# A change to a kernel

A Trainium2 kernel in raw Bass for eight cores. Each change is traced through the code before it is run; then its result is given, and at the end why.

## The inputs

From the reference program:

~~~python
kernel_name = 'mk_seq_preln_d1_jaxref_1024_809a32'
def setup_inputs(seed: int = 0):
    np.random.seed(seed)
    _w = jnp.asarray
    def _L0_attn_setup():
        import jax, jax.numpy as jnp
        import numpy as np
        B, T, D, H = (2, 2048, 1024, 16)
        Dh = D // H
        def _rope(q, k):
            t = q.shape[2]
            dh = q.shape[3]
            inv_freq = 1.0 / 10000.0 ** (jnp.arange(0, dh, 2, dtype=jnp.float32) / dh)
            pos = jnp.arange(t, dtype=jnp.float32)
            freqs = pos[:, None] * inv_freq[None, :]
            sin = jnp.sin(freqs)[None, None]
            cos = jnp.cos(freqs)[None, None]
            def rot(x):
                xe, xo = (x[..., ::2], x[..., 1::2])
                re = xe * cos - xo * sin
                ro = xe * sin + xo * cos
                return jnp.stack([re, ro], axis=-1).reshape(x.shape)
            return (rot(q), rot(k))
        key = jax.random.key(seed)
        k1, k2, k3 = jax.random.split(key, 3)
        s = 1.0 / np.sqrt(D)
        return {'x': jax.random.normal(k1, (B, T, D), dtype=jnp.float32), 'w_qkv': jax.random.normal(k2, (3 * D, D), dtype=jnp.float32) * s, 'b_qkv': jnp.zeros((3 * D,), dtype=jnp.float32), 'w_out': jax.random.normal(k3, (D, D), dtype=jnp.float32) * s, 'b_out': jnp.zeros((D,), dtype=jnp.float32)}
    _L0_attn_in = _L0_attn_setup()
    def _L0_ffn_setup():
        import jax, jax.numpy as jnp
        import numpy as np
        OUT_FEATURES = 512
        IN_FEATURES = 512
        def _unfold_tt(G1, G2):
            W = jnp.einsum('abcd,cefg->abefdg', G1, G2)
            return W.reshape(OUT_FEATURES, IN_FEATURES)
        key = jax.random.key(seed)
        ks = jax.random.split(key, 5)
        std = np.sqrt(2.0 / IN_FEATURES).astype(np.float32)
        x = jax.random.normal(ks[0], (8, 4096, 2 * IN_FEATURES), dtype=jnp.float32)
        G1_R = jax.random.uniform(ks[1], (1, 32, 4, 32), jnp.float32, -std, std)
        G2_R = jax.random.uniform(ks[2], (4, 16, 1, 16), jnp.float32, -std, std)
        G1_I = jax.random.uniform(ks[3], (1, 32, 4, 32), jnp.float32, -std, std)
        G2_I = jax.random.uniform(ks[4], (4, 16, 1, 16), jnp.float32, -std, std)
        bias_real = jnp.zeros((OUT_FEATURES,), jnp.float32)
        bias_imag = jnp.zeros((OUT_FEATURES,), jnp.float32)
        return {'x': x, 'G1_R': G1_R, 'G2_R': G2_R, 'G1_I': G1_I, 'G2_I': G2_I, 'bias_real': bias_real, 'bias_imag': bias_imag}
    _L0_ffn_in = _L0_ffn_setup()
    _d = {
        "L0_attn_x": _L0_attn_in["x"],
        "L0_attn_w_qkv": _L0_attn_in["w_qkv"],
        "L0_attn_b_qkv": _L0_attn_in["b_qkv"],
        "L0_attn_w_out": _L0_attn_in["w_out"],
        "L0_attn_b_out": _L0_attn_in["b_out"],
        "L0_ffn_G1_R": _L0_ffn_in["G1_R"],
        "L0_ffn_G2_R": _L0_ffn_in["G2_R"],
        "L0_ffn_G1_I": _L0_ffn_in["G1_I"],
        "L0_ffn_G2_I": _L0_ffn_in["G2_I"],
        "L0_ffn_bias_real": _L0_ffn_in["bias_real"],
        "L0_ffn_bias_imag": _L0_ffn_in["bias_imag"],
    }
    _x0 = _d["L0_attn_x"]
    _d["L0_attn_x"] = jax.random.normal(jax.random.fold_in(jax.random.key(seed), 1), (16, 2048, 1024), dtype=_x0.dtype)
    del _x0
    return _d
~~~

## The kernel

This version passes the check below. Parts that the changes do not touch are left out, as marked.

~~~python
import numpy as np
import contextlib
import ml_dtypes
import concourse.bass as bass
import concourse.mybir as mybir
from concourse.bass_utils import run_bass_kernel_spmd
F32 = mybir.dt.float32
BF16 = mybir.dt.bfloat16
AF = mybir.ActivationFunctionType
ALU = mybir.AluOpType
AX = mybir.AxisListType
NCORES = 8
D = 1024
DH = 64
NFREQ = 32
SPW = 512
# ... lines 17 to 23 stand in the diff
    r = 0
    for base in (0, D):
        for jb in range(4):
            for eo in (0, 1):
                for hm in range(4):
                    for i in range(NFREQ):
                        perm[r] = base + 64 * (4 * jb + hm) + 2 * i + eo
                        r += 1
    return perm
def _theta_tables(T):
# ... lines 34 to 37 left out
    for shift in (0.0, np.pi / 2):
        red = np.mod(th + shift + np.pi, 2 * np.pi) - np.pi
        hi = np.clip(red.astype(np.float32), -3.1415925, 3.1415925)
        out.append(np.tile(hi, (4, 1)))
    return out
def _host_consts(T):
    c = {}
    c["ident"] = np.eye(128, dtype=np.float32).astype(ml_dtypes.bfloat16)
    c["posmask"] = (np.triu(np.ones((128, 128), np.float32), k=1) * MASKED
# ... lines 47 to 51 left out
def _beats(NB, TT):
    out = []
    for b in range(NB):
        for g in range(4):
            for tt in range(TT):
                nh = 4 if tt < 4 else 2 if tt < 8 else 1
                for h0 in range(0, 4, nh):
                    out.append((b, g, tt, h0, nh))
    return out
def _slot_parts(beat, i):
    b, g, tt, h0, nh = beat
    nk = 128 * (tt + 1)
    if nh == 4:
        return [(2 * i, 0, nk, 0), (2 * i + 1, 0, nk, SPW)]
    if nh == 2:
        return [(h0 + i, 0, nk, 0)]
    return [(h0, 0, 1024, 0)] if i == 0 else [(h0, 1024, nk - 1024, 0)]
class Plan:
    def __init__(self, NB, TT):
        self.NB, self.TT = NB, TT
        self.beats = beats = _beats(NB, TT)
        self.N = N = len(beats)
        self.first, self.last = {}, {}
        for k, (b, g, tt, h0, nh) in enumerate(beats):
# ... lines 76 to 88 stand in the diff
        jobs = []
        where = {}
        def job(key, nominal, deadline, cost, *needs):
            jobs.append((nominal, deadline, cost, key, needs))
        def start(s):
            return self.first[s // 4, s % 4, 0] if s < 4 * NB else N
        def span_jobs(s, sp, nq, nv, dq, dv):
            b, g = s // 4, s % 4
            x = [(("XT", b, t), 1.5) for t in range(4 * sp, 4 * sp + 4)]
            for m in "QK":
                u = 8 * s + 2 * sp + (m == "K")
                for eo in range(2):
                    before = [(("F", u - 1, 1), 2.0)] if eo == 0 and u > 0 else []
                    if eo == 1:
                        before = [(("F", u, 0), 0)]
                    job(("F", u, eo), nq, dq - (3.5 if m == "Q" else 0), 1.75, *x, *before)
            for h in range(2):
                job(("V", s, sp, h), nv, dv, 1.75, *x)
        big = 10 ** 6
        for s in range(4 * NB):
            b, g = s // 4, s % 4
            s0, sn = start(s), start(s + 1)
            if s == 0:
                for t in range(4):
                    job(("XT", 0, t), -60, -50, 0.7)
                span_jobs(0, 0, -50, -50, -40, -40)
                for t in range(4, 8):
                    job(("XT", 0, t), -40, -30, 0.7)
                span_jobs(0, 1, -30, -2, -8, 2)
                for t in range(8, 12):
                    job(("XT", 0, t), -6, 2, 0.7)
# ... lines 120 to 129 left out
            if g == 3 and b + 1 < NB:
                for t in range(TT):
                    last = ("F", 8 * s + 2 * (t // 4) + 1, 1)
# ... lines 133 to 136 left out
            if g == 3:
                for t in range(TT):
# ... lines 139 to 143 left out
                    job(("X2", b, t), nom + 2.5, dl + 4, 0.7, (("OP", b, t, 1), 3.0),
# ... lines 145 to 148 left out
        jobs.sort(key=lambda j: j[0])
        self.fills = []
        self.at = at = {}
        self.pos = pos = where
        self.xorder = []
        self.lorder = []
        free = []
        credit = 0.0
        left = list(jobs)
        def put(k, half, key):
            at.setdefault((k, half), []).append(len(self.fills))
            pos[key] = k + 0.5 * half
            self.fills.append(key)
        def eligible(key, needs, now):
            if any(n not in pos or pos[n] + lag > now for n, lag in needs):
                return False
            if key[0] in ("XT", "OP") and (key[0] == "XT" or key[3] == 0):
                n = len(self.xorder)
                if n >= NX and (free[n - NX] is None or free[n - NX] + 2.0 > now):
                    return False
            if key[0] in ("XT", "X2") and len(self.lorder) >= NH:
                return pos[self.lorder[-NH]] + 2.0 <= now and pos[self.lorder[-1]] + 0.5 <= now
            return True
        def placed(k, half, key):
            put(k, half, key)
# ... lines 174 to 180 stand in the diff
            if key[0] == "FF" and key[3] == 1:
                free[self.xorder.index(("OP",) + key[1:3])] = now + 2.5
            if key[0] in ("XT", "X2"):
                self.lorder.append(key[:3])
        k = -64
        while left or k < N + LAG + 1:
            for half in range(2):
                now = k + 0.5 * half
                if 0 <= k < N:
                    b, g, tt, h0, nh = beats[k]
                    cols = 128 * (tt + 1) * nh
                    T = 1.4 * max(2.2, cols / 960 + 0.155 * 2 + 0.6, cols / 1200 + 0.19 * nh + 0.5)
# ... lines 193 to 196 left out
                if half == 0 and 0 <= q < N and (beats[q][4] != 1 or beats[q][3] % 2):
                    put(k, 0, ("PV", q))
                    b, g, tt, h0, nh = beats[q]
                    credit -= (tt + 1) * max(nh, 2) * 0.06
                credit = min(credit, 2.5)
                for turn in range(2 - len(at.get((k, half), [])) if 0 <= k < N else 99):
                    ready = [j for j in left if j[0] <= now and eligible(j[3], j[4], now)]
                    late = sorted((j for j in ready if j[1] <= now), key=lambda j: j[1])
# ... lines 205 to 212 left out
        self.K0 = min(kk for kk, _ in at) - 6
        self.K1 = k + 8
        for b in range(1, NB):
            for t in range(TT):
                assert pos["OP", b - 1, t, 1] < self.first[b, 0, t] + LAG, (b, t)
        for s in range(4 * NB):
            for sp in range(4):
                k0 = self.first[s // 4, s % 4, 4 * sp]
                assert pos["F", 8 * s + 2 * sp + 1, 1] <= k0 - 4.5 or s + sp == 0, (s, sp)
                assert pos["V", s, sp, 1] < k0 + LAG, (s, sp)
        self.num = {key: j for j, key in enumerate(self.fills)}
        self.nth = {}
        count = {}
        kind = {"F": "qe", "V": "ve", "XT": "xt", "X2": "xt", "OP": "x2", "FF": "y",
                "PV": "n", "BO": "bo"}
        for key in self.fills:
            c = kind[key[0]]
            count[c] = count.get(c, 0) + 1
            self.nth[key] = count[c]
        self.pv_of = {}
        for key in self.fills:
            if key[0] == "PV":
                q = key[1]
                self.pv_of[q] = key
                if beats[q][4] == 1:
                    self.pv_of[q - 1] = key
# ... lines 239 to 245 stand in the diff
                p = k + 0.5 * half
                if key[0] in ("F", "V", "XT", "X2"):
                    self.act.setdefault((k, half), []).append(key)
                if key[0] in ("OP", "FF", "PV", "BO"):
                    self.dve.setdefault((k, half), []).append(key)
                if key[0] == "XT":
                    n = self.xorder.index(key)
                    st.append((p - 3.5, ("ST",) + key[1:3]))
                    pool.append((p - 6.5, ("LD", n)))
                if key[0] == "OP" and key[3] == 0:
                    n = self.xorder.index(key[:3])
# ... lines 257 to 274 stand in the diff
            sp.append((k + 1.3, ("PT", k)))
        for c in range(8):
            pool.append((6 + 1.5 * c, ("WO", c)))
        pool.append((3, ("FFLD", 0)))
        for i in range(8):
            pool.append((28 + 6 * i, ("UN", i)))
        load = {}
# ... lines 282 to 291 stand in the diff
            load[n] = max(load[n], done.get(n - NX, -999) + 0.01, load.get(n - 1, -999) + 0.001)
        pool = [(load[key[1]] if key[0] == "LD" else p, key) for p, key in pool]
        pool.sort(key=lambda e: e[0])
        sp.sort(key=lambda e: e[0])
        self.pool_order = [key for _, key in pool]
# ... lines 297 to 303 stand in the diff
def build_nc(NB, T):
    TT = T // 128
    NSP = T // SPW
    P = Plan(NB, TT)
    beats, N, EXP, JM = P.beats, P.N, P.EXP, P.JM
    fills, num, nth = P.fills, P.num, P.nth
# ... lines 310 to 326 left out
    def sem(name):
        return es.enter_context(nc.semaphore(name))
    def sb(name, shape, dt=F32):
        return es.enter_context(nc.sbuf_tensor(name, shape, dt))
    with es:
        ident = sb("identS", [128, 128], BF16)
        posmask = sb("maskS", [128, 128], BF16)
        sel = [sb(f"selS{i}", [128, 128], BF16) for i in range(2)]
        biasT = sb("biasT", [128, D], BF16)
        bcols = sb("bcolsS", [128, 16])
        bvcol = sb("bvcolS", [128, 8], BF16)
# ... lines 338 to 344 stand in the diff
        wt = [sb(f"wtS{i}", [128, 2048], BF16) for i in range(2)]
        xT = sb("xT", [128, 8 * T], BF16)
        oT = sb("oT", [128, 8 * T], BF16)
        qS = sb("qS", [128, 4 * 2 * SPW], BF16)
        kS = sb("kS", [128, KR * 2 * SPW], BF16)
        vS = sb("vS", [128, KR * 16 * 65], BF16)
        wS = sb("wS", [128, 8 * 768], BF16)
        pS = [sb(f"pS{i}", [128, T], BF16) for i in range(NP)]
        ptS = [sb(f"ptS{i}", [128, T], BF16) for i in range(NPT)]
        onS = [sb(f"onS{i}", [128, 256], BF16) for i in range(NO)]
        xr = [sb(f"xr{i}", [128, D]) for i in range(NX)]
        xh = [sb(f"xh{i}", [128, D], BF16) for i in range(NH)]
# ... lines 357 to 363 stand in the diff
        un_v = oT32[:, 6656:6720]
        un_p = oT32[:, 6720:7232]
        un_a = oT32[:, 7232:7744]
        bo_f = oT32[0:1, 5120:6144]
        sc = es.enter_context(nc.psum_tensor("sc", [128, 3 * 1024], F32))
        gb = [es.enter_context(nc.psum_tensor(f"gb{i}", [128, SPW], F32)) for i in range(2)]
        s_c, s_b, s_w, s_wo, s_g, s_fl = map(sem, ("s_c", "s_b", "s_w", "s_wo", "s_g", "s_fl"))
        s_th = [sem(f"s_th{s}") for s in range(NSP)]
        s_x = [sem(f"s_xl{i}") for i in range(NX)]
        s_set, s_trig, s_un, s_wt, s_bo = map(
            sem, ("s_set", "s_trig", "s_un", "s_wt", "s_bo"))
        s_s, s_fill = sem("s_s"), sem("s_fill")
        s_qe, s_ve, s_xt, s_n, s_x2, s_y = map(
            sem, ("s_qe", "s_ve", "s_xt", "s_n", "s_x2", "s_y"))
# ... lines 378 to 384 stand in the diff
                 "PV": s_n, "BO": s_bo}
# ... lines 386 to 392 stand in the diff
        store_of = {}
        for key in P.pool_order:
            if key[0] == "OUT":
# ... lines 396 to 401 stand in the diff
                if n > 0:
                    e.wait_ge(s_on[r], 16 * n)
        v4 = vS.ap().rearrange("p (n t h w) -> p n t h w", n=KR, t=4, h=4)
        q3 = qS.ap().rearrange("p (n c f) -> p n c f", n=4, c=2)
        k3 = kS.ap().rearrange("p (n c f) -> p n c f", n=KR, c=2)
        xT3 = xT.ap().rearrange("p (c t) -> p c t", c=8)
        oT3 = oT.ap().rearrange("p (c t) -> p c t", c=8)
        w3 = wS.ap().rearrange("p (c f) -> p c f", c=8)
        wo3 = wo.ap().rearrange("p (c f) -> p c f", c=8)
        def last_fill(s, sp):
            return max([num["F", 8 * s + 2 * sp + 1, 1], num["V", s, sp, 1]])
        block = es.enter_context(nc.Block())
        @block.sync
        def _(e):
            e.dma_start(out=ident.ap(), in_=d_c["ident"]).then_inc(s_c, 16)
            e.dma_start(out=bcols.ap(), in_=d_bcols).then_inc(s_c, 16)
            e.dma_start(out=posmask.ap(), in_=d_c["posmask"]).then_inc(s_c, 16)
# ... lines 419 to 421 left out
            for key in P.sp_order:
                if key[0] == "PT":
                    k = key[1]
                    b, g, tt, h0, nh = beats[k]
                    w = 128 * (tt + 1) * nh
                    e.wait_ge(s_exp, EXP[2 * k + 1])
                    if k >= NPT:
                        e.wait_ge(s_fill, num[P.pv_of[k - NPT]] + 1)
# ... lines 430 to 439 stand in the diff
                        e.wait_ge(s_fill, num["OP", b - 1, tt, 1] + 1)
                    elif g == 2 and tt == 0:
# ... lines 442 to 472 stand in the diff
                b, g, tt, h0, nh = beats[k]
# ... lines 474 to 501 stand in the diff
                if eo == 0:
                    if m == 0 and sp == 0:
                        e.wait_ge(s_w, 128 * (s + 1))
                    e.wait_ge(s_xt, nth["XT", s // 4, 4 * sp + 3])
                c0 = 256 * m + 128 * eo
                for c in range(8):
                    mm = e.matmul(bank[0:128, 0:SPW], w3[:, c, c0:c0 + 128],
                                  xT3[:, c, SPW * sp:SPW * sp + SPW],
                                  start=(c == 0), stop=(c == 7))
                mm.then_inc(s_fill, 1)
            def project_v(j, bank, s, sp, half):
                e.wait_ge(s_w, 128 * (s + 1))
                e.wait_ge(s_xt, nth["XT", s // 4, 4 * sp + 3])
                for t in range(2):
                    tt = 4 * sp + 2 * half + t
                    for c in range(8):
                        mm = e.matmul(bank[0:128, 256 * t:256 * t + 256],
# ... lines 519 to 521 left out
                mm.then_inc(s_fill, 1)
            def turn(j, bank, key):
                n = P.lorder.index(key)
                e.wait_ge(s_xh, n + 1)
                if n == 0:
                    e.wait_ge(s_c, 48)
                for c in range(8):
                    mm = e.transpose(bank.ap().bitcast(BF16)[0:128, 128 * c:128 * c + 128],
                                     xh[n % NH].ap()[:, 128 * c:128 * c + 128],
                                     ident.ap())
                mm.then_inc(s_fill, 1)
            def values(j, bank, q):
                b, g, tt, h0, nh = beats[q]
                s = 4 * b + g
                heads = [(q, h0 + i, (tt + 1) * i) for i in range(nh)]
                if nh == 1:
                    heads = [(q - 1, h0 - 1, 0), (q, h0, 0)]
                e.wait_ge(s_ve, nth["V", s, tt // 4, 1])
                for kq in sorted({kq for kq, _, _ in heads}):
                    e.wait_ge(s_pt[kq % NPT], 16 * (kq // NPT + 1))
                for n, (kq, h, c0) in enumerate(heads):
                    for c in range(tt + 1):
                        mm = e.matmul(bank[0:128, 65 * n:65 * n + 65],
                                      ptS[kq % NPT].ap()[:, 128 * (c0 + c):128 * (c0 + c) + 128],
                                      v4[:, (4 * s + c // 4) % KR, c % 4, h, :],
                                      start=(c == 0), stop=(c == tt))
# ... lines 548 to 554 stand in the diff
                             wo3[:, c, SPW * half:SPW * half + SPW],
                             start=(c == 0), stop=False)
                e.matmul(bank[0:128, 0:SPW], sel[0].ap(),
                         biasT.ap()[:, SPW * half:SPW * half + SPW],
                         start=False, stop=True).then_inc(s_fill, 1)
            def ffn(j, bank, b, tt, half):
                e.wait_ge(s_xt, nth["X2", b, tt])
# ... lines 562 to 568 left out
                e.matmul(bank[0:128, 0:SPW], sel[1].ap(),
                         biasT.ap()[:, SPW * half:SPW * half + SPW],
                         start=False, stop=True).then_inc(s_fill, 1)
            def out_bias(j, bank, half):
                e.wait_ge(s_wo, 128)
                e.wait_ge(s_b, 32)
                for c in range(8):
                    mm = e.matmul(bank[0:1, 0:SPW], bvcol.ap()[:, c:c + 1],
                                  wo3[:, c, SPW * half:SPW * half + SPW],
                                  start=(c == 0), stop=(c == 7))
                mm.then_inc(s_fill, 1)
            def fill_half(k, half):
                for j in P.at.get((k, half), []):
# ... lines 582 to 605 left out
        def _(e):
# ... lines 607 to 617 left out
            e.tensor_scalar(bcols.ap()[:, 0:8], bcols.ap()[:, 0:8], -0.125, None,
                            ALU.mult).then_inc(s_set, 1)
            def minimum(k, i):
                b, g, tt, h0, nh = beats[k]
                sl = 2 * k + i
                m = mn.ap()[:, 8 * (k % 4):8 * (k % 4) + 8]
                e.wait_ge(s_s, sl + 1)
                parts = _slot_parts(beats[k], i)
                if len(parts) == 2:
                    w = parts[0][2]
                    src = sc[0:128, slot(sl):slot(sl) + 1024].rearrange(
                        "p (h f) -> p h f", h=2)[:, :, 0:w]
                    e.tensor_reduce(m[:, 2 * i:2 * i + 2], src, AX.X, ALU.min
                                    ).then_inc(s_min, 1)
                else:
                    w = parts[0][2]
                    e.tensor_reduce(m[:, i:i + 1], sc[0:128, slot(sl):slot(sl) + w],
# ... lines 635 to 658 stand in the diff
            def statistics(key):
# ... lines 660 to 673 stand in the diff
                    nbn += 1
# ... lines 675 to 680 stand in the diff
                xn = P.xorder.index(key[:3])
                x = xr[xn % NX].ap()[:, SPW * half:SPW * half + SPW]
                if half == 0:
                    e.wait_ge(*x_loaded(xn))
                e.wait_ge(s_fill, j + 1)
                e.tensor_tensor(x, x, gb[j % 2][0:128, 0:SPW], ALU.add).then_inc(s_x2, 1)
                if half == 1:
                    statistics(("X2", b, tt))
            def result(key):
                j = num[key]
                b, tt, half = key[1:]
                x = xr[P.xorder.index(("OP", b, tt)) % NX].ap()[:, SPW * half:SPW * half + SPW]
                e.wait_ge(s_fill, j + 1)
                e.tensor_tensor(x, x, gb[j % 2][0:128, 0:SPW], ALU.add).then_inc(s_y, 1)
            def bias_row(key):
                j, half = num[key], key[1]
                e.wait_ge(s_fill, j + 1)
                e.wait_ge(s_g, 16)
                e.wait_ge(s_set, 7)
                e.tensor_tensor(biasT.ap()[0:1, SPW * half:SPW * half + SPW],
                                gb[j % 2][0:1, 0:SPW],
                                bo_f[:, SPW * half:SPW * half + SPW], ALU.add
                                ).then_inc(s_bo, 1)
            def between(k, half):
                for key in P.dve.get((k, half), []):
                    if key[0] == "PV":
# ... lines 707 to 712 stand in the diff
                        result(key)
                    else:
                        bias_row(key)
            for k in range(P.K0, P.K1):
                if 0 <= k < N:
# ... lines 718 to 723 left out
        def _(e):
            def trig(s):
                e.wait_ge(s_th[s], 16)
                e.activation(out=s4.ap()[:, SPW * s:SPW * s + SPW], in_=th[s][:, 0:512],
# ... lines 728 to 730 left out
            def exponentials(k, i):
                b, g, tt, h0, nh = beats[k]
                sl = 2 * k + i
                m = mn.ap()[:, 8 * (k % 4):8 * (k % 4) + 8]
                if i == 0 and k >= NP:
                    e.wait_ge(s_pt[(k - NP) % NPT], 16 * ((k - NP) // NPT + 1))
                if nh > 1:
                    e.wait_ge(s_min, sl + 1)
                elif i == 0:
                    e.wait_ge(s_m, JM[k])
                for h, k0, w, col in _slot_parts(beats[k], i):
                    at = k0 + (h - h0) * 128 * (tt + 1)
                    mc = 2 if nh == 1 else h - h0
                    e.activation(out=pS[k % NP].ap()[:, at:at + w],
                                 in_=sc[0:128, slot(sl) + col:slot(sl) + col + w],
                                 func=AF.Exp, scale=-1.0, bias=m[:, mc:mc + 1]
                                 ).then_inc(s_exp, 1)
            def projected(key):
                j = num[key]
                u, eo = key[1:]
                g, m = u // 8 % 4, u % 2
                e.wait_ge(s_fill, j + 1)
                if u == 0 and eo == 0:
                    e.wait_ge(s_set, 7)
                if eo == 0 and u > 0:
                    e.wait_ge(s_rp, u)
# ... lines 757 to 761 left out
            def valued(key):
                j = num[key]
                s, sp, half = key[1:]
                e.wait_ge(s_fill, j + 1)
                old = s - 1 if sp >= 2 else s - 2
                if old >= 0:
                    e.wait_ge(s_fill, num["PV", P.last[old // 4, old % 4, TT - 1]] + 1)
                e.activation(out=v4[:, (4 * s + sp) % KR, 2 * half:2 * half + 2, :, 0:64],
# ... lines 770 to 772 left out
            def turned(key):
                j = num[key]
# ... lines 775 to 777 left out
                e.wait_ge(s_fill, j + 1)
                if kind == "XT":
                    e.activation(out=xT3[:, :, 128 * tt:128 * tt + 128], in_=src,
                                 func=AF.Copy).then_inc(s_xt, 1)
                else:
                    prev = P.lorder[:P.lorder.index(key)]
                    x2 = [p for p in prev if p[0] == "X2"]
                    if x2:
                        e.wait_ge(s_fill, num[("FF",) + x2[-1][1:] + (1,)] + 1)
                    e.activation(out=x2T.ap()[:, 0:D].rearrange("p (c t) -> p c t", c=8),
                                 in_=src, func=AF.Copy)
                    e.activation(out=x2T.ap()[:, D:D + 512].rearrange(
                        "p (c t) -> p c t", c=4), in_=src[:, 4:8, :],
# ... lines 791 to 797 stand in the diff
                e.wait_ge(s_ln, n + 1)
                e.activation(out=a[:, 14:15], in_=a[:, 14:15], func=AF.Exp, scale=-0.5
                             ).then_inc(s_rstd, 1)
            def between(k, half):
                for key in P.act.get((k, half), []):
                    if key[0] == "RS":
                        deviation(key[1:])
                    elif key[0] == "F":
                        projected(key)
                    elif key[0] == "V":
# ... lines 808 to 812 left out
            for k in range(P.K0, P.K1):
# ... lines 814 to 820 left out
        def _(e):
            nrm = nun = 0
            def load_w(s):
                if s > 0:
                    e.wait_ge(s_fill, last_fill(s - 1, 3) + 1)
# ... lines 826 to 828 left out
            def load_x(n):
                kind, b, tt = P.xorder[n]
                if n >= NX:
                    okind, ob, ott = P.xorder[n - NX]
                    if okind == "XT":
                        e.wait_ge(s_xh, P.lorder.index((okind, ob, ott)) + 1)
                    else:
# ... lines 836 to 871 stand in the diff
                mi, ch = i // 4, i % 4
                if ch == 0:
                    e.wait_ge(s_un, nun)
                    e.dma_start(out=oT32[:, 6144:6720], in_=d_gg[mi]).then_inc(s_fl, 16)
                    e.wait_ge(s_fl, 16 * (mi + 1))
                acc = un_a.rearrange("p (b f) -> p b f", f=16)
                prod = un_p.rearrange("p (b f) -> p b f", f=16)
                for c in range(4):
# ... lines 880 to 884 left out
                    e.tensor_tensor(acc if c == 0 else prod, u, v, ALU.mult).then_inc(s_un, 1)
                    nun += 1
                    if c > 0:
                        e.wait_ge(s_un, nun)
                        e.tensor_tensor(acc, acc, prod, ALU.add).then_inc(s_un, 1)
                        nun += 1
                e.wait_ge(s_un, nun)
                e.tensor_scalar(wt[mi].ap()[:, SPW * ch:SPW * ch + SPW], un_a, 1.0, None,
                                ALU.mult).then_inc(s_un, 1)
# ... lines 894 to 896 left out
            first = [key for key in P.pool_order if key[0] == "LD"][:NX]
            for key in first:
                load_x(key[1])
            load_w(0)
            for key in P.pool_order:
                if key in first:
# ... lines 903 to 910 stand in the diff
                    load_w(key[1])
                elif key[0] == "WO":
                    c = key[1]
                    e.dma_start(out=wo3[:, c, :], in_=d_woutT[128 * c:128 * c + 128, :]
                                ).then_inc(s_wo, 16)
                elif key[0] == "FFLD":
# ... lines 917 to 921 left out
                elif key[0] == "UN":
                    unfold(key[1])
                else:
                    b, tt = key[1:]
                    n = P.xorder.index(("OP", b, tt))
                    e.wait_ge(s_y, nth["FF", b, tt, 1])
                    e.dma_start(out=d_y[b, 128 * tt:128 * tt + 128, :], in_=xr[n % NX].ap()
                                ).then_inc(s_out[n % NX], 16)
            for r in range(NX):
                e.wait_ge(s_out[r], 16 * out_count[r])
    return nc
def kernel(L0_attn_x, L0_attn_w_qkv, L0_attn_b_qkv, L0_attn_w_out, L0_attn_b_out,
# ... lines 934 to 936 left out
    B, T, _ = x.shape
    NB = B // NCORES
# ... lines 939 to 960 left out
        cores.append(np.concatenate([u.reshape(128, 512), v.reshape(128, 64)], axis=1))
# ... lines 962 to 972 left out
~~~

## The check

Each version is built for the chip and then run in the instruction-level simulator with its race detector on. The run must end, and the outputs must be finite and agree with the reference within bounds. A version can fail by a data race, a semaphore race, a deadlock, NaN or inf, wrong values, a read of memory that it has not written, or a refusal by the build. The simulator fills memory that was never written with NaN and refuses most reads of bytes that still belong to an earlier tile.

## Change 1, to the kernel above

~~~diff
--- before.py
+++ after.py
@@ -17,7 +17,7 @@
 EPS = 1e-5
 MASKED = 30000.0
 LAG = 4
-NP, NPT, NX, NO, NH = 3, 5, 3, 3, 2
+NP, NPT, NX, NO, NH, NST = 3, 5, 3, 3, 2, 6
 KR = 6
 def _qk_perm():
     perm = np.zeros(2 * D, dtype=np.int64)
@@ -76,13 +76,22 @@
             self.first.setdefault((b, g, tt), k)
             self.last[b, g, tt] = k
         self.EXP, self.JM = [], []
-        ne = nj = 0
+        self.SLOT, self.PREV = [], []
+        ne = nj = at = 0
+        user = [-1] * 6
         for bt in beats:
             nj += bt[4] == 1
             self.JM.append(nj)
             for i in range(2):
-                ne += len(_slot_parts(bt, i))
+                parts = _slot_parts(bt, i)
+                ne += len(parts)
                 self.EXP.append(ne)
+                need = -(-(parts[-1][3] + parts[-1][2]) // SPW)
+                at = at if at + need <= 6 else 0
+                self.SLOT.append(SPW * at)
+                self.PREV.append(max(user[at:at + need]))
+                user[at:at + need] = [len(self.SLOT) - 1] * need
+                at += need
         self.place()
     def place(self):
         NB, TT, N, beats = self.NB, self.TT, self.N, self.beats
@@ -174,7 +183,7 @@
             now = k + 0.5 * half
             if key[0] == "XT":
                 self.xorder.append(key)
-                free.append(now - 1.0)
+                free.append(now - 0.5)
             if key[0] == "OP" and key[3] == 0:
                 self.xorder.append(key[:3])
                 free.append(None)
@@ -239,7 +248,8 @@
         self.others()
     def others(self):
         self.dve, self.act, self.pool, self.sp = {}, {}, {}, {}
-        pool, sp, st, rs = [], [], [], []
+        pool, sp, st, rs, ln = [], [], [], [], []
+        done = {}
         for (k, half), ns in sorted(self.at.items()):
             for j in ns:
                 key = self.fills[j]
@@ -257,18 +267,19 @@
                     pool.append((p - 2.5, ("LD", n)))
                 if key[0] in ("XT", "X2"):
                     rs.append((p - 2.0, ("RS",) + key))
-                    pool.append((p - 1.5, ("LN",) + key))
+                    ln.append((p - 1.0, ("LN",) + key))
+                    if key[0] == "XT":
+                        done[self.xorder.index(key)] = p - 0.5
                 if key[0] == "FF" and key[3] == 1:
                     pool.append((p + 1.3, ("OUT",) + key[1:3]))
                 if key[0] == "F" and key[2] == 1:
                     pool.append((p + 1.0, ("ROPE", key[1])))
-                    sp.append((p + 3.3, ("STACK", key[1])))
                 if key[0] == "V" and key[2] == 3 and key[3] == 1 and key[1] + 1 < 4 * self.NB:
                     pool.append((max(p, self.pos["F", 8 * key[1] + 7, 1]) + 1.5,
                                  ("W", key[1] + 1)))
-                if key[0] == "PV":
+                if key[0] == "PV" and key[1] == self.last[self.beats[key[1]][:3]]:
                     sp.append((p + 1.4, ("ON", key[1])))
-        for got, where in ((st, self.dve), (rs, self.act)):
+        for got, where in ((ln + st, self.dve), (rs, self.act)):
             for p, key in reversed(sorted(got, key=lambda e: e[0])):
                 where.setdefault((int(np.floor(p)), int(2 * p) % 2), []).insert(0, key)
         for k in range(self.N):
@@ -282,10 +293,7 @@
         for p, key in pool:
             if key[0] == "LD":
                 load[key[1]] = p
-        done = {}
         for p, key in pool:
-            if key[0] == "LN" and key[1] == "XT":
-                done[self.xorder.index(key[1:])] = p
             if key[0] == "OUT":
                 done[self.xorder.index(("OP",) + key[1:])] = p + 1.2
         for n in range(len(self.xorder)):
@@ -297,7 +305,7 @@
         self.sp_order = [key for _, key in sp]
         lds = [key[1] for key in self.pool_order if key[0] == "LD"]
         assert lds == sorted(lds)
-        lns = [key[1:] for key in self.pool_order if key[0] == "LN"]
+        lns = [key[1:] for at in sorted(self.dve) for key in self.dve[at] if key[0] == "LN"]
         assert lns == self.lorder, [(a, b_) for a, b_ in zip(lns, self.lorder) if a != b_][:4]
         roots = [key[1:] for at in sorted(self.act) for key in self.act[at] if key[0] == "RS"]
         assert roots == self.lorder, [(a, b_) for a, b_ in zip(roots, self.lorder) if a != b_][:4]
@@ -338,7 +346,7 @@
         mn = sb("mnS", [128, 32])
         rcp = sb("rcpS", [128, 16])
         eps = sb("epsS", [128, 1])
-        lnst = [sb(f"lnS{i}", [128, 16]) for i in range(3)]
+        lnst = [sb(f"lnS{i}", [128, 16]) for i in range(NST)]
         c4 = sb("c4", [128, T], BF16)
         s4 = sb("s4", [128, T], BF16)
         wo = sb("woS", [128, 8 * D], BF16)
@@ -357,7 +365,6 @@
         x2T = sb("x2T", [128, D + 512], BF16)
         eo_f = sb("eoF", [128, 2 * SPW])
         eo_t = sb("eoT", [128, 2 * SPW])
-        stg = sb("stg", [128, 2 * SPW], BF16)
         oT32 = oT.ap().bitcast(F32)
         th = [oT32[:, 1024 * s:1024 * s + 1024] for s in range(NSP)]
         un_u = oT32[:, 6144:6656]
@@ -378,7 +385,7 @@
         s_min, s_m, s_exp, s_rc = map(sem, ("s_min", "s_m", "s_exp", "s_rc"))
         s_pt = [sem(f"s_pt{i}") for i in range(NPT)]
         s_on = [sem(f"s_on{i}") for i in range(NO)]
-        s_rm, s_rp, s_rs = map(sem, ("s_rm", "s_rp", "s_rs"))
+        s_rm, s_rp = map(sem, ("s_rm", "s_rp"))
         s_bn, s_st, s_ln, s_rstd, s_xh = map(sem, ("s_bn", "s_st", "s_ln", "s_rstd", "s_xh"))
         s_out = [sem(f"s_out{i}") for i in range(NX)]
         kinds = {"F": s_qe, "V": s_ve, "XT": s_xt, "X2": s_xt, "OP": s_x2, "FF": s_y,
@@ -386,7 +393,7 @@
         def released(j):
             return kinds[fills[j][0]], nth[fills[j]]
         def slot(sl):
-            return 1024 * (sl % 3)
+            return P.SLOT[sl]
         def x_loaded(n):
             return s_x[n % NX], 16 * (n // NX + 1)
         out_count = {}
@@ -396,6 +403,8 @@
                 n = P.xorder.index(("OP",) + key[1:])
                 out_count[n % NX] = out_count.get(n % NX, 0) + 1
                 store_of[n] = 16 * out_count[n % NX]
+        def rows(b, g, tt):
+            return TT * (4 * b + g) + tt
         def on_landed(e, q):
             for r in range(NO):
                 n = len([i for i in range(q + 1) if i % NO == r])
@@ -430,10 +439,10 @@
                     e.dma_start_transpose(
                         out=ptS[k % NPT].ap()[:, 0:w].rearrange("p (c q) -> p c q", q=128),
                         in_=pS[k % NP].ap()[:, 0:w]).then_inc(s_pt[k % NPT], 16)
-                elif key[0] == "ON":
+                else:
                     b, g, tt, h0, nh = beats[key[1]]
-                    q = nth["PV", key[1]] - 1
-                    e.wait_ge(s_n, q + 1)
+                    q = rows(b, g, tt)
+                    e.wait_ge(s_n, nth["PV", key[1]])
                     if q == 0:
                         e.wait_ge(s_trig, 2 * NSP)
                     if b > 0:
@@ -442,31 +451,9 @@
                         e.wait_ge(s_bo, 2)
                     elif g == 3 and tt == 0:
                         e.wait_ge(s_wt, 8)
-                    c0, nch = (2 * g, 2) if nh == 4 else (2 * g + h0 // 2, 1)
                     e.dma_start_transpose(
-                        out=oT3[:, c0:c0 + nch, 128 * tt:128 * tt + 128],
-                        in_=onS[q % NO].ap()[:, 0:128 * nch]).then_inc(s_on[q % NO], 16)
-                else:
-                    u = key[1]
-                    s, sp, m = u // 8, u // 2 % 4, u % 2
-                    e.wait_ge(s_rp, u + 1)
-                    if m == 0:
-                        if s > 0:
-                            e.wait_ge(s_s, 2 * P.last[(s - 1) // 4, (s - 1) % 4, 4 * sp + 3] + 2)
-                        dst, n = q3, sp
-                    else:
-                        n = 4 * s + sp
-                        old = s - 1 if sp >= 2 else s - 2
-                        if old >= 0:
-                            e.wait_ge(s_s, 2 * P.last[old // 4, old % 4, TT - 1] + 2)
-                        dst, n = k3, n % KR
-                    for hm in range(4):
-                        for eo in range(2):
-                            r0 = 64 * (hm % 2) + 32 * eo
-                            e.dma_start(out=dst[r0:r0 + 32, n, hm // 2, :],
-                                        in_=stg.ap()[32 * hm:32 * hm + 32,
-                                                     SPW * eo:SPW * eo + SPW]
-                                        ).then_inc(s_rs, 16)
+                        out=oT3[:, 2 * g:2 * g + 2, 128 * tt:128 * tt + 128],
+                        in_=onS[q % NO].ap()).then_inc(s_on[q % NO], 16)
         @block.tensor
         def _(e):
             def scores(k, i):
@@ -474,28 +461,43 @@
                 s = 4 * b + g
                 sl = 2 * k + i
                 if i == 0 and tt % 4 == 0 and k == P.first[b, g, tt]:
-                    e.wait_ge(s_rs, 128 * (8 * s + 2 * (tt // 4) + 2))
-                if sl >= 3:
-                    e.wait_ge(s_exp, EXP[sl - 3])
-                parts = _slot_parts(beats[k], i)
+                    e.wait_ge(s_rp, 8 * s + 2 * (tt // 4) + 2)
+                if P.PREV[sl] >= 0:
+                    e.wait_ge(s_exp, EXP[P.PREV[sl]])
                 diag = nh > 1 or i == 1
-                for h, k0, w, col in parts:
-                    r0 = 64 * (h % 2)
-                    o = slot(sl) + col
-                    for c0 in range(0, w, SPW):
-                        cw = min(SPW, w - c0)
-                        ks = (k0 + c0) // SPW
-                        end = diag and c0 + cw == w
-                        mm = e.matmul(sc[0:128, o + c0:o + c0 + cw],
-                                      q3[r0:r0 + 64, tt // 4, h // 2,
-                                         128 * (tt % 4):128 * (tt % 4) + 128],
-                                      k3[r0:r0 + 64, (4 * s + ks) % KR, h // 2, 0:cw],
-                                      start=True, stop=not end)
-                if diag:
-                    for h, k0, w, col in parts:
-                        o = slot(sl) + col + w - 128
-                        mm = e.matmul(sc[0:128, o:o + 128], ident.ap(), posmask.ap(),
-                                      start=False, stop=True)
+                pieces = [(h, slot(sl) + col + c0, min(SPW, w - c0), k0 + c0)
+                          for h, k0, w, col in _slot_parts(beats[k], i)
+                          for c0 in range(0, w, SPW)]
+                def part(n, eo, start, stop):
+                    h, o, w, kk = pieces[n]
+                    r0 = 32 * ((h + 2 * eo) % 4)
+                    return e.matmul(sc[0:128, o:o + w],
+                                    q3[r0:r0 + 32, tt // 4, eo,
+                                       128 * (tt % 4):128 * (tt % 4) + 128],
+                                    k3[r0:r0 + 32, (4 * s + kk // SPW) % KR, eo, 0:w],
+                                    start=start, stop=stop)
+                def mask(n):
+                    h, o, w, kk = pieces[n]
+                    e.matmul(sc[0:128, o + w - 128:o + w], ident.ap(), posmask.ap(),
+                             start=False, stop=False)
+                if nh == 4:
+                    part(0, 0, True, False)
+                    part(1, 0, True, False)
+                    mask(0)
+                    mask(1)
+                    part(0, 1, False, True)
+                    mm = part(1, 1, False, True)
+                elif len(pieces) == 2:
+                    part(0, 0, True, False)
+                    part(1, 1, True, False)
+                    if diag:
+                        mask(1)
+                    part(0, 1, False, True)
+                    mm = part(1, 0, False, True)
+                else:
+                    part(0, 0, True, False)
+                    mask(0)
+                    mm = part(0, 1, False, True)
                 mm.then_inc(s_s, 1)
             def project(j, bank, u, eo):
                 s, sp, m = u // 8, u // 2 % 4, u % 2
@@ -548,7 +550,7 @@
                 mm.then_inc(s_fill, 1)
             def out_proj(j, bank, b, tt, half):
                 if half == 0:
-                    on_landed(e, nth["PV", P.last[b, 3, tt]] - 1)
+                    on_landed(e, rows(b, 3, tt))
                     e.wait_ge(s_bo, 2)
                 for c in range(8):
                     e.matmul(bank[0:128, 0:SPW], oT3[:, c, 128 * tt:128 * tt + 128],
@@ -635,24 +637,26 @@
                                     AX.X, ALU.min).then_inc(s_min, 1)
                 if nh == 1 and i == 1:
                     e.wait_ge(s_min, sl + 1)
-                    e.tensor_tensor(m[:, 2:3], m[:, 0:1], m[:, 1:2], ALU.min
-                                    ).then_inc(s_m, 1)
+                    e.tensor_reduce(m[:, 2:3], m[:, 0:2], AX.X, ALU.min).then_inc(s_m, 1)
             def divide(key):
                 nonlocal nrc
                 b, g, tt, h0, nh = beats[key[1]]
                 j, q = num[key], nth[key] - 1
                 nh = max(nh, 2)
+                first = 0 if nh == 4 else h0 // 2 * 2
+                blk = rows(b, g, tt)
                 o = gb[j % 2][0:128, 0:65 * nh].rearrange("p (h w) -> p h w", h=nh)
                 r = rcp.ap()[:, 4 * (q % 4):4 * (q % 4) + nh]
                 e.wait_ge(s_fill, j + 1)
                 e.reciprocal(r.rearrange("p (h w) -> p h w", w=1), o[:, :, 64:65]
                              ).then_inc(s_rc, 1)
                 nrc += 1
-                if q >= NO:
-                    e.wait_ge(s_on[q % NO], 16 * (q // NO))
+                if blk >= NO:
+                    e.wait_ge(s_on[blk % NO], 16 * (blk // NO))
                 e.wait_ge(s_rc, nrc)
                 e.tensor_tensor(
-                    onS[q % NO].ap()[:, 0:64 * nh].rearrange("p (h w) -> p h w", h=nh),
+                    onS[blk % NO].ap()[:, 64 * first:64 * (first + nh)].rearrange(
+                        "p (h w) -> p h w", h=nh),
                     o[:, :, 0:64],
                     r.rearrange("p (h w) -> p h w", w=1).to_broadcast([128, nh, 64]),
                     ALU.mult).then_inc(s_n, 1)
@@ -660,14 +664,14 @@
                 nonlocal nbn
                 n = P.lorder.index(key)
                 xn = P.xorder.index(key if key[0] == "XT" else ("OP",) + key[1:])
-                a = lnst[n % 3].ap()
+                a = lnst[n % NST].ap()
                 x = xr[xn % NX].ap()
                 if key[0] == "XT":
                     e.wait_ge(*x_loaded(xn))
                 else:
                     e.wait_ge(s_x2, nth["OP", key[1], key[2], 1])
-                if n >= 3:
-                    e.wait_ge(s_xh, n - 2)
+                if n >= NST:
+                    e.wait_ge(s_xh, n - NST + 1)
                 for h in range(2):
                     e.bn_stats(a[:, 6 * h:6 * h + 6], x[:, 512 * h:512 * h + 512]
                                ).then_inc(s_bn, 1)
@@ -675,6 +679,15 @@
                 e.wait_ge(s_bn, nbn)
                 e.bn_aggr(a[:, 12:14], a[:, 0:12].rearrange("p (c f) -> p c f", f=6)
                           ).then_inc(s_st, 1)
+            def normalise(key):
+                n = P.lorder.index(key)
+                xn = P.xorder.index(key if key[0] == "XT" else ("OP",) + key[1:])
+                a = lnst[n % NST].ap()
+                e.wait_ge(s_rstd, n + 1)
+                if n >= NH:
+                    e.wait_ge(s_fill, num[P.lorder[n - NH]] + 1)
+                e.tensor_scalar(xh[n % NH].ap(), xr[xn % NX].ap(), a[:, 12:13], a[:, 14:15],
+                                ALU.subtract, ALU.mult).then_inc(s_xh, 1)
             def residual(key):
                 j = num[key]
                 b, tt, half = key[1:]
@@ -707,6 +720,8 @@
                         divide(key)
                     elif key[0] == "ST":
                         statistics(("XT",) + key[1:])
+                    elif key[0] == "LN":
+                        normalise(key[1:])
                     elif key[0] == "OP":
                         residual(key)
                     elif key[0] == "FF":
@@ -791,7 +806,7 @@
                         func=AF.Copy, scale=-1.0).then_inc(s_xt, 1)
             def deviation(key):
                 n = P.lorder.index(key)
-                a = lnst[n % 3].ap()
+                a = lnst[n % NST].ap()
                 e.wait_ge(s_st, n + 1)
                 e.activation(out=a[:, 14:15], in_=a[:, 13:14], func=AF.Ln, bias=eps.ap()
                              ).then_inc(s_ln, 1)
@@ -836,36 +851,38 @@
                         e.wait_ge(s_out[n % NX], store_of[n - NX])
                 e.dma_start(out=xr[n % NX].ap(), in_=d_x[b, 128 * tt:128 * tt + 128, :]
                             ).then_inc(s_x[n % NX], 16)
-            def normalise(key):
-                n = P.lorder.index(key)
-                xn = P.xorder.index(key if key[0] == "XT" else ("OP",) + key[1:])
-                a = lnst[n % 3].ap()
-                e.wait_ge(s_rstd, n + 1)
-                if n >= NH:
-                    e.wait_ge(s_fill, num[P.lorder[n - NH]] + 1)
-                e.tensor_scalar(xh[n % NH].ap(), xr[xn % NX].ap(), a[:, 12:13], a[:, 14:15],
-                                ALU.subtract, ALU.mult).then_inc(s_xh, 1)
             def rotate(u):
                 nonlocal nrm
-                sp = u // 2 % 4
+                s, sp, m = u // 8, u // 2 % 4, u % 2
                 ev, od = eo_f.ap()[:, 0:SPW], eo_f.ap()[:, SPW:2 * SPW]
                 t1, t2 = eo_t.ap()[:, 0:SPW], eo_t.ap()[:, SPW:2 * SPW]
                 c = c4.ap()[:, SPW * sp:SPW * sp + SPW]
-                s = s4.ap()[:, SPW * sp:SPW * sp + SPW]
+                sn = s4.ap()[:, SPW * sp:SPW * sp + SPW]
                 if u < 2 * NSP:
                     e.wait_ge(s_trig, 2 * sp + 2)
                 e.wait_ge(s_qe, 2 * u + 2)
-                e.tensor_tensor(t1, od, s, ALU.mult).then_inc(s_rm, 1)
-                e.tensor_tensor(t2, ev, s, ALU.mult).then_inc(s_rm, 1)
-                e.wait_ge(s_rm, 6 * u + 2)
+                e.tensor_tensor(t1, od, sn, ALU.mult).then_inc(s_rm, 1)
+                e.tensor_tensor(t2, ev, sn, ALU.mult).then_inc(s_rm, 1)
+                e.wait_ge(s_rm, 7 * u + 2)
                 e.tensor_tensor(ev, ev, c, ALU.mult).then_inc(s_rm, 1)
                 e.tensor_tensor(od, od, c, ALU.mult).then_inc(s_rm, 1)
-                if u > 0:
-                    e.wait_ge(s_rs, 128 * u)
-                e.wait_ge(s_rm, 6 * u + 4)
-                e.tensor_tensor(stg.ap()[:, 0:SPW], ev, t1, ALU.subtract).then_inc(s_rm, 1)
-                e.tensor_tensor(stg.ap()[:, SPW:2 * SPW], od, t2, ALU.add).then_inc(s_rm, 1)
-                e.wait_ge(s_rm, 6 * u + 6)
+                if m == 0:
+                    dst = q3[:, sp]
+                    if s > 0:
+                        e.wait_ge(s_s, 2 * P.last[(s - 1) // 4, (s - 1) % 4, 4 * sp + 3] + 2)
+                else:
+                    dst = k3[:, (4 * s + sp) % KR]
+                    old = s - 1 if sp >= 2 else s - 2
+                    if old >= 0:
+                        e.wait_ge(s_s, 2 * P.last[old // 4, old % 4, TT - 1] + 2)
+                e.wait_ge(s_rm, 7 * u + 4)
+                e.tensor_tensor(dst[:, 0, :], ev, t1, ALU.subtract).then_inc(s_rm, 1)
+                e.wait_ge(s_rm, 7 * u + 5)
+                for h in range(2):
+                    e.tensor_tensor(dst[64 - 64 * h:128 - 64 * h, 1, :],
+                                    od[64 * h:64 * h + 64, :], t2[64 * h:64 * h + 64, :],
+                                    ALU.add).then_inc(s_rm, 1)
+                e.wait_ge(s_rm, 7 * u + 7)
                 e.sem_inc(s_rp, 1)
             def unfold(i):
                 nonlocal nun
@@ -903,8 +920,6 @@
                     continue
                 if key[0] == "LD":
                     load_x(key[1])
-                elif key[0] == "LN":
-                    normalise(key[1:])
                 elif key[0] == "ROPE":
                     rotate(key[1])
                 elif key[0] == "W":
~~~

### Trace

1. The diff in order.
 - `NST` = 6 is new.
 - `Plan.__init__` packs score slots into 6 banks through `SLOT` and `PREV`.
 - `placed` moves `free` for XT from now-1.0 to now-0.5.
 - `others` moves LN from the pool list to the DVE list at p-1.0, drops STACK, and keeps one ON per block.
 - `lnst` has NST buffers. `stg` and `s_rs` go.
 - `slot` reads `P.SLOT`; `rows` numbers the blocks of `onS`.
 - `scores` runs K=32 row tiles with mask matmuls between them.
 - `tensor_reduce` replaces a minimum; `divide` writes at `64 * first`.
 - `normalise` moves to DVE.
 - `rotate` writes `q3` and `k3` directly, with seven `s_rm` counts.

2. Slot packing. For nh=4 the last part has col 512 and width up to 512, so need = 2. For nh=2, nk is 640 to 1024, so need = 2. For nh=1, need is 2, then 1 (tt 8 to 11) or 2 (tt 12 to 15). Strip 0: 24 slots of 2 end aligned; tt 8 to 11 go 0-1, 2, 3-4, 5; tt 12 to 15 add 32 slots and stop at bank 4. Strip 1 starts at 4 and ends at 2. Strip 2 at tt=8 goes 2-3, 4, then 5+2 > 6 gives 0-1, 2, 3-4, 5. It reaches tt=12 at 3: 3-4, 0-1, 2-3. That last slot has PREV = sl-2.

3. Does PREV cover every reader? `s_exp >= EXP[PREV]` counts exponentials in slot order, so all earlier owners are finished. DVE minima precede the exponentials through `s_min` or `s_m`. Both slots of one beat never overlap, so `s_m`, which needs both, cannot wait on itself. With sl-2, `scores(k+1,0)` waits on exp(k,0), which needs `scores(k,1)`, already issued. Whether a fill stands between depends on the PE loop, whose lines are left out; the old ring had `scores(k+1,1)` waiting on the same exponential.

4. Layout. `project` gives 32 rows per head for each eo. `dst[:, 0, :]` puts the even half of head h at 32h. For the odd half, `dst[64 - 64 * h:128 - 64 * h, 1, :]` sends heads 0, 1 to 64, 96 and heads 2, 3 to 0, 32. `r0 = 32 * ((h + 2 * eo) % 4)` gives 64, 96, 0, 32 for eo=1. They match, and q and k share the layout.

5. Row tiles in one bank. The Trainium skill's PSUM page says different row tiles must not write one bank at once. nh=4: part(0,0) uses row 0 in bank A, part(1,0) row 32 in B; the masks use all 128 rows and so meet every row group; then rows 64 and 96. The masks separate the tiles. Two pieces without a mask (nh=1, i=0): row h to A, row h+2 to B, row h+2 to A, row h to B, all 512 wide. The third shares its row tile with the second, which ends no earlier than the first, since the TensorE page states in-order starts and ends. The fourth follows the third in order and shares its row with the first; B's earlier writer, the second, precedes the third on that same tile. With a diagonal, mask(1) separates. A single piece has mask(0) between.

6. Accumulation. Each piece owns a bank; its first part has start=True, the mask start=False on the last 128 columns, the other part stop=True. No second start clears a bank midway. Only the last matmul raises `s_s`, and matmuls complete in order, so the short last part does not overtake.

7. `rotate`. Counts are 2, 4, 5, 7 per u; the waits 7u+2, 7u+4, 7u+5 and 7u+7 fit. Pool is the only incrementer. Is a Pool output at 64 from inputs at 0 legal? Inputs share a start and blocks are 64 wide at 0 or 64; the Trainium skill gives no refusal for a shifted output, though it describes each core as working on its own 16 partitions. This stays a residual doubt. No Pool instruction reads `dst`. PE waits `s_rp >= 8s+2(tt//4)+2`, which is the K projection's count.

8. Removed waits. The STACK block's two `s_s` waits reappear in `rotate`. `stg` reuse is gone with `stg`. `eo_f` reuse still rests on `s_rp`, raised after 7u+7. Can Pool blocking on `s_s` stall an LD that DVE needs? The nominal times of later strips are left out.

9. LN on DVE. ST(n) waits for load n, which waits `s_xh` of n-3 when that is an XT. Could ST(n) precede LN(n-3) on DVE? `eligible` forces pos[n] >= pos[n-2]+2.0 and pos[n] >= pos[n-1]+0.5, so pos[n] >= pos[n-3]+2.5. First trips: -60, -60, -58, -57.5. ST(3) lands at -61.0 and LN(0) at -61.0, a tie. `ln + st` with a stable sort, reversed and inserted at 0, puts LN first. With two OPs between two XTs in `xorder`, only 1.5 is guaranteed; the turn costs make such closeness unlikely, but no printed line bounds it.

10. LN's other waits. RS at p-2.0 precedes LN at p-1.0. Turn n-2 is at or before p-2.0. `statistics` at n=6 waits `s_xh >= 1`, which is LN 0, long done. PE reads `xh` after `s_xh`; the FF add into `xr` follows on DVE. The tile is read after its own load or `s_x2` wait.

11. `onS`. Block q = 16(4b+g)+tt. For nh=2, heads 0-1 write columns 0-127 and heads 2-3 write 128-255; for nh=1, h0=1 and 3 give first 0 and 2. ON waits `s_n` of the block's last PV, so both halves are written. Reuse waits `16 * (blk // NO)` on a ring of 3: block 3 waits 16, which is block 0's store. `on_landed` counts blocks likewise.

12. The reduce of `m[:, 0:2]` waits `s_min >= sl+1`, so both columns are there. Space falls by `stg` (2 KiB a partition) and grows by 192 bytes.

13. Forecast: every printed wait and index matches. The riskiest new access is the DVE order of ST(3) against LN(0), closed by `ln + st`. What remains is a deadlock from unseen schedule positions or a refusal of the shifted Pool output; a pass is likelier.

Verdict before the run: it passes the check (chance of passing: 75 in 100).

### Result

The version failed with a data race.

~~~text
PsumBankConflict: PSUM bank conflict (core 0): PE WRITE(sc) and the earlier PE WRITE(sc) both use PSUM bank 0, partitions 0-31, and nothing orders them: the earlier instruction is PE instruction #225 and engine PE is only synchronized with PE instructions through #192. PSUM collision: two Tensor Engine matmuls from different row tiles (stationary operands at SBUF partitions 0 and 64, tiling mode 32x128) write the same PSUM bank quadrant (partitions 0-127 and 0-127) without ordering. The PE array runs different row tiles of one tiling mode concurrently; on trn2 this is NRT error 1004 (PSUM_COLLISION) at 4 or more fp32 columns per matmul and silently wrong sums at 1-2 columns.
Prior Instruction I-1702 :  PE Matmult out=[dt.float32@sc_set:[[3072, 128], [1, 128]]] in=[dt.bfloat16@kS_set:[[6144, 32], [1, 128]], dt.bfloat16@qS_set:[[4096, 32], [1, 128]]] start_tensor_calc=True stop_tensor_calc=False tile_size=(32, 128) tile_position=(0, 0) 
Current Instruction I-1706 :  PE Matmult out=[dt.float32@sc_set:[[3072, 128], [1, 128]]] in=[dt.bfloat16@kS_set+393728:[[6144, 32], [1, 128]], dt.bfloat16@qS_set+262656:[[4096, 32], [1, 128]]] start_tensor_calc=False stop_tensor_calc=True tile_size=(32, 128) tile_position=(64, 0) 
~~~

## Why change 1 failed

Another version passed the same check. Against the failing version (the hunks that bear on the fault; 2 others are left out):

~~~diff
--- before.py
+++ after.py
@@ -461,43 +462,28 @@
                 s = 4 * b + g
                 sl = 2 * k + i
                 if i == 0 and tt % 4 == 0 and k == P.first[b, g, tt]:
-                    e.wait_ge(s_rp, 8 * s + 2 * (tt // 4) + 2)
+                    e.wait_ge(s_rs, 32 * (8 * s + 2 * (tt // 4) + 2))
                 if P.PREV[sl] >= 0:
                     e.wait_ge(s_exp, EXP[P.PREV[sl]])
+                parts = _slot_parts(beats[k], i)
                 diag = nh > 1 or i == 1
-                pieces = [(h, slot(sl) + col + c0, min(SPW, w - c0), k0 + c0)
-                          for h, k0, w, col in _slot_parts(beats[k], i)
-                          for c0 in range(0, w, SPW)]
-                def part(n, eo, start, stop):
-                    h, o, w, kk = pieces[n]
-                    r0 = 32 * ((h + 2 * eo) % 4)
-                    return e.matmul(sc[0:128, o:o + w],
-                                    q3[r0:r0 + 32, tt // 4, eo,
-                                       128 * (tt % 4):128 * (tt % 4) + 128],
-                                    k3[r0:r0 + 32, (4 * s + kk // SPW) % KR, eo, 0:w],
-                                    start=start, stop=stop)
-                def mask(n):
-                    h, o, w, kk = pieces[n]
-                    e.matmul(sc[0:128, o + w - 128:o + w], ident.ap(), posmask.ap(),
-                             start=False, stop=False)
-                if nh == 4:
-                    part(0, 0, True, False)
-                    part(1, 0, True, False)
-                    mask(0)
-                    mask(1)
-                    part(0, 1, False, True)
-                    mm = part(1, 1, False, True)
-                elif len(pieces) == 2:
-                    part(0, 0, True, False)
-                    part(1, 1, True, False)
-                    if diag:
-                        mask(1)
-                    part(0, 1, False, True)
-                    mm = part(1, 0, False, True)
-                else:
-                    part(0, 0, True, False)
-                    mask(0)
-                    mm = part(0, 1, False, True)
+                for h, k0, w, col in parts:
+                    r0 = 64 * (h % 2)
+                    o = slot(sl) + col
+                    for c0 in range(0, w, SPW):
+                        cw = min(SPW, w - c0)
+                        ks = (k0 + c0) // SPW
+                        end = diag and c0 + cw == w
+                        mm = e.matmul(sc[0:128, o + c0:o + c0 + cw],
+                                      q3[r0:r0 + 64, tt // 4, h // 2,
+                                         128 * (tt % 4):128 * (tt % 4) + 128],
+                                      k3[r0:r0 + 64, (4 * s + ks) % KR, h // 2, 0:cw],
+                                      start=True, stop=not end)
+                if diag:
+                    for h, k0, w, col in parts:
+                        o = slot(sl) + col + w - 128
+                        mm = e.matmul(sc[0:128, o:o + 128], ident.ap(), posmask.ap(),
+                                      start=False, stop=True)
                 mm.then_inc(s_s, 1)
             def project(j, bank, u, eo):
                 s, sp, m = u // 8, u // 2 % 4, u % 2
@@ -863,9 +849,14 @@
                 e.wait_ge(s_qe, 2 * u + 2)
                 e.tensor_tensor(t1, od, sn, ALU.mult).then_inc(s_rm, 1)
                 e.tensor_tensor(t2, ev, sn, ALU.mult).then_inc(s_rm, 1)
-                e.wait_ge(s_rm, 7 * u + 2)
+                e.wait_ge(s_rm, 6 * u + 2)
                 e.tensor_tensor(ev, ev, c, ALU.mult).then_inc(s_rm, 1)
                 e.tensor_tensor(od, od, c, ALU.mult).then_inc(s_rm, 1)
+                if u > 0:
+                    e.wait_ge(s_rs, 32 * u)
+                e.wait_ge(s_rm, 6 * u + 4)
+                e.tensor_tensor(stg.ap()[:, 0:SPW], ev, t1, ALU.subtract).then_inc(s_rm, 1)
+                e.tensor_tensor(stg.ap()[:, SPW:2 * SPW], od, t2, ALU.add).then_inc(s_rm, 1)
                 if m == 0:
                     dst = q3[:, sp]
                     if s > 0:
@@ -875,15 +866,11 @@
                     old = s - 1 if sp >= 2 else s - 2
                     if old >= 0:
                         e.wait_ge(s_s, 2 * P.last[old // 4, old % 4, TT - 1] + 2)
-                e.wait_ge(s_rm, 7 * u + 4)
-                e.tensor_tensor(dst[:, 0, :], ev, t1, ALU.subtract).then_inc(s_rm, 1)
-                e.wait_ge(s_rm, 7 * u + 5)
-                for h in range(2):
-                    e.tensor_tensor(dst[64 - 64 * h:128 - 64 * h, 1, :],
-                                    od[64 * h:64 * h + 64, :], t2[64 * h:64 * h + 64, :],
-                                    ALU.add).then_inc(s_rm, 1)
-                e.wait_ge(s_rm, 7 * u + 7)
+                e.wait_ge(s_rm, 6 * u + 6)
                 e.sem_inc(s_rp, 1)
+                for pair in range(2):
+                    e.dma_start(out=dst[:, pair, :], in_=stg.ap()[64 * pair:64 * pair + 64, :]
+                                ).then_inc(s_rs, 16)
             def unfold(i):
                 nonlocal nun
                 mi, ch = i // 4, i % 4
~~~

The failure lies in the new `scores`. For tt=0, slot 0, `part(0, 0, True, False)` writes `sc` bank 0 from `r0 = 32 * ((h + 2 * eo) % 4)` = 0. `part(0, 1, False, True)` then writes the same bank from r0 = 64. I-1702 and I-1706 are four ids apart, as the five calls `part`, `part`, `mask`, `mask`, `part` give. The printed offsets agree: 64·6144+512 = 393728 for `kS` and 64·4096+512 = 262656 for `qS`. Only matmuls stand between the two, with no wait.

The deciding rule is in the message and in the Trainium skill's PSUM page: different row tiles must not write one bank at once, and software must synchronise them. The checker does not take queue order, or the mask between them, as that order.

The repair's first printed hunk gives each score piece one K=64 matmul at `r0 = 64 * (h % 2)`. Two heads of a slot sit in different banks, and the mask uses all 128 rows, so it is no second row tile of that mode. The other two printed hunks put each head's 64 rows on adjacent partitions again, which is the layout this needs. The passing kernel was protected the same way. The repair cures the fault, since the second row tile is gone from the bank.

On a chip, overlapping writes would give error 1004 or wrong sums. Whether a full-array mask keeps these two apart, no page settles; not run.

The trace in hindsight. Step 5 went wrong. It cited the PSUM rule, then closed it with "the masks use all 128 rows and so meet every row group" and "The masks separate the tiles". It assumed that a full-row matmul, or in-order starts and ends, counts as synchronisation. The TensorE page says matmuls of different row tiles overlap while starting and ending in order, so FIFO order alone does not exclude concurrent writes. The printed code shows each piece given two parts in one bank at r0 values 64 partitions apart, with no semaphore wait between; within a slot, the removed code's score matmuls gave each bank one row tile.

The unmasked, diagonal and single-piece cases in step 5 break the same rule. Step 13 then named only a deadlock or a refused Pool output as what remained, and so left this fault out.

Step 7's doubt rested on each core owning fixed partitions; the cores are counted from the operand's start. The waits `7 * u + 4` and `7 * u + 5` order those accesses. That shifted output was not shown to fail, and the passing version does not have it. Step 9's suspected order reversal was not what failed.

To carry over. When a change splits a contraction into row tiles that accumulate in one PSUM bank quadrant, list the start partition and tiling mode of every matmul into that bank quadrant and require a wait or an explicit drain between differing row tiles of one tiling mode. Do not count matmul issue order or an intervening full-array matmul as that order.
